# A change to a kernel

A Trainium2 kernel in Tile for eight cores. Each change is traced through the code before it is run; then its result is given, and at the end why.

## The inputs

From the reference program:

~~~python
kernel_name = 'mk_prb_d1_jaxref_r4_d49618'
~~~

The reference program's inputs, by name, type and shape, before any split over the cores:

~~~text
L0_attn_x: bfloat16 [8, 1024, 256]
L0_attn_W_in: bfloat16 [256, 512]
L0_attn_b_in: bfloat16 [512]
L0_attn_conv_w: bfloat16 [256, 1, 4]
L0_attn_conv_b: bfloat16 [256]
L0_attn_W_bc: bfloat16 [256, 32]
L0_attn_b_bc: bfloat16 [32]
L0_attn_W_dt: bfloat16 [256, 256]
L0_attn_b_dt: bfloat16 [256]
L0_attn_A_log: bfloat16 [256, 16]
L0_attn_D: bfloat16 [256]
L0_attn_W_out: bfloat16 [256, 256]
L0_attn_b_out: bfloat16 [256]
L0_attn_ln_g: bfloat16 [256]
L0_attn_ln_b: bfloat16 [256]
L0_ffn_gate_w: bfloat16 [256, 8]
L0_ffn_w1: bfloat16 [8, 256, 512]
L0_ffn_b1: bfloat16 [8, 512]
L0_ffn_ln1_g: bfloat16 [8, 512]
L0_ffn_ln1_b: bfloat16 [8, 512]
L0_ffn_w2: bfloat16 [8, 512, 256]
L0_ffn_b2: bfloat16 [8, 256]
L0_ffn_ln_g: bfloat16 [256]
L0_ffn_ln_b: bfloat16 [256]
~~~

## The kernel

This version passes the check below.

~~~python
from concourse import bass, mybir
from concourse.masks import make_identity
BF = mybir.dt.bfloat16
F32 = mybir.dt.float32
I32 = mybir.dt.int32
U32 = mybir.dt.uint32
ALU = mybir.AluOpType
ACT = mybir.ActivationFunctionType
AX = mybir.AxisListType
ENG = mybir.EngineType
EPS = 1e-5
NT = 8
NS = 23
BATCHES = [list(range(0, 6)), list(range(6, 12)), list(range(12, 18)), list(range(18, 23))]
LOOK = 12
def input_shard_spec():
    e8 = ("core_a", "core_b", "hbm")
    return {"L0_attn_x": (e8, None, None), "L0_ffn_w1": (e8, None, None), "L0_ffn_w2": (e8, None, None)}
def sync_dep(tc, a, b):
    tc.add_manual_dep(a.ins, b.ins.name, mybir.DependencyInfo(mybir.DependencyClass.Sync, mybir.DependencyReason.DATA), reason="dram rows")
def kernel(tc, ins, outs):
    nc = tc.nc
    V, S, G, T = nc.vector, nc.scalar, nc.gpsimd, nc.tensor
    dma = nc.sync.dma_start
    i_ = lambda n: ins["L0_" + n]
    with (
        tc.sbuf_pool(name="const", bufs=1) as cp,
        tc.sbuf_pool(name="work", bufs=1) as wp,
        tc.psum_pool(name="psum", bufs=1) as pp,
        tc.tile_pool(name="dram", bufs=1, space=bass.MemoryType.DRAM) as dp,
        tc.manual_schedule(engines={ENG.Activation, ENG.PE, ENG.DVE, ENG.Pool}),
    ):
        banks = [pp.tile([128, 512], F32, name=f"bank{i}") for i in range(4)]
        turn = [0]
        def view(b, off, shape, dt):
            n = 1
            for d in shape[1:]:
                n *= d
            cols = n if dt == F32 else n // 2
            a = banks[b][:, off:off + cols]
            if dt != F32:
                a = a.bitcast(dt)
            if len(shape) == 3:
                a = a.rearrange("p (a b) -> p a b", a=shape[1])
            elif len(shape) == 4:
                a = a.rearrange("p (a b c) -> p a b c", a=shape[1], b=shape[2])
            return a
        def pm(shape, dt, name):
            turn[0] += 1
            return view(turn[0] % 4, 0, shape, dt)
        halves = [0]
        def ph2(shape, dt):
            halves[0] += 1
            h = halves[0] % 8
            return view(h // 2, 256 * (h % 2), shape, dt)
        def spin(n):
            for _ in range(n):
                T.matmul(banks[0][:], fill[:, 0:128], fill[:], start=True, stop=True)
        ident = cp.tile([128, 128], BF, name="ident")
        make_identity(nc, ident[:])
        eps_c = cp.tile([128, 1], F32, name="eps_c")
        V.memset(eps_c[:], EPS)
        ones = cp.tile([128, 128], BF, name="ones")
        V.memset(ones[:], 1.0)
        fill = cp.tile([128, 512], BF, name="fill")
        V.memset(fill[:], 0.0)
        spin(13)
        x_sb = cp.tile([128, NT, 256], BF, name="x_sb", tag="x_sb")
        xv = i_("attn_x")[0].rearrange("(k p) d -> p k d", p=128)
        w_in = cp.tile([128, 2, 512], BF, name="w_in")
        dma(out=x_sb[:, 0:2, :], in_=xv[:, 0:2, :])
        dma(out=x_sb[:, 2:4, :], in_=xv[:, 2:4, :])
        cw = cp.tile([128, 2, 4], BF, name="cw")
        dma(out=cw[:], in_=i_("attn_conv_w")[:, 0, :].rearrange("(k p) j -> p k j", p=128))
        dma(out=w_in[:], in_=i_("attn_W_in")[:, :].rearrange("(k p) o -> p k o", p=128))
        a_log = cp.tile([128, 2, 16], BF, name="a_log")
        dma(out=a_log[:], in_=i_("attn_A_log")[:, :].rearrange("(k p) n -> p k n", p=128))
        cv = cp.tile([128, 10], BF, name="cv")
        for nm, a, b in (("attn_b_in", 0, 4), ("attn_conv_b", 4, 6), ("attn_b_dt", 6, 8), ("attn_D", 8, 10)):
            dma(out=cv[:, a:b], in_=i_(nm)[:].rearrange("(k p) -> p k", p=128))
        w1o = cp.tile([128, 2, 512], BF, name="w1o", tag="w1o")
        dma(out=w1o[:], in_=i_("ffn_w1")[0].rearrange("(k p) h -> p k h", p=128))
        dma(out=x_sb[:, 4:8, :], in_=xv[:, 4:8, :])
        w2o = cp.tile([128, 4, 256], BF, name="w2o", tag="w2o")
        dma(out=w2o[:], in_=i_("ffn_w2")[0].rearrange("(k p) d -> p k d", p=128))
        w_bc = cp.tile([128, 2, 32], BF, name="w_bc")
        dma(out=w_bc[:], in_=i_("attn_W_bc")[:, :].rearrange("(k p) o -> p k o", p=128))
        w_dt = cp.tile([128, 2, 256], BF, name="w_dt")
        dma(out=w_dt[:], in_=i_("attn_W_dt")[:, :].rearrange("(k p) o -> p k o", p=128))
        gate_w = cp.tile([128, 2, 8], BF, name="gate_w")
        dma(out=gate_w[:], in_=i_("ffn_gate_w")[:, :].rearrange("(k p) o -> p k o", p=128))
        b_bcc = cp.tile([16, 1], BF, name="b_bcc")
        dma(out=b_bcc[:], in_=i_("attn_b_bc")[16:32].unsqueeze(1))
        b_bcr = cp.tile([128, 32], BF, name="b_bcr")
        V.memset(b_bcr[:], 0.0)
        dma(out=b_bcr[0:1, :], in_=i_("attn_b_bc")[:].unsqueeze(0))
        pid = nc.sync.partition_id()
        gown = cp.tile([128, 512], BF, name="gown")
        dma(out=gown[:], in_=i_("ffn_ln1_g")[bass.ds(pid, 1), :].rearrange("o h -> (o h)").partition_broadcast(128))
        b1row = cp.tile([128, 512], BF, name="b1row")
        dma(out=b1row[:], in_=i_("ffn_b1")[bass.ds(pid, 1), :].rearrange("o h -> (o h)").partition_broadcast(128))
        b1col = cp.tile([128, 4], BF, name="b1col")
        dma(out=b1col[:], in_=i_("ffn_b1")[bass.ds(pid, 1), :].rearrange("o (j p) -> p (o j)", p=128))
        zt = cp.tile([128, 256], BF, name="zt")
        V.memset(zt[:], 0.0)
        xs_d = dp.tile([NS * 128, 256], BF, name="xs_d")
        ys_d = dp.tile([NS * 128, 256], BF, name="ys_d")
        dma(out=xs_d[:, :].rearrange("(j p) d -> p j d", p=128), in_=zt[:].unsqueeze(1).to_broadcast([128, NS, 256]))
        b1e = cp.tile([8, 512], BF, name="b1e")
        dma(out=b1e[:], in_=i_("ffn_b1")[:, :])
        g1e = cp.tile([8, 512], BF, name="g1e")
        dma(out=g1e[:], in_=i_("ffn_ln1_g")[:, :])
        brows = cp.tile([128, 8, 512], BF, name="brows", tag="brows")
        b2e = cp.tile([128, 256], BF, name="b2e")
        V.memset(b2e[:], 0.0)
        b_outr = cp.tile([128, 256], BF, name="b_outr")
        V.memset(b_outr[:], 0.0)
        cwf = cp.tile([128, 2, 4], F32, name="cwf")
        G.tensor_copy(cwf[:], cw[:])
        dconv = cp.tile([128, 2, 4, 128], BF, name="dconv")
        for h in range(2):
            for j in range(4):
                G.tensor_scalar(dconv[:, h, j, :], ident[:], cwf[:, h, j:j + 1], None, op0=ALU.mult)
        cvf = cp.tile([128, 10], F32, name="cvf")
        G.tensor_copy(cvf[:], cv[:])
        b_in, conv_b, b_dt, dvec = cvf[:, 0:4], cvf[:, 4:6], cvf[:, 6:8], cvf[:, 8:10]
        b_bccf = cp.tile([16, 1], F32, name="b_bccf")
        G.tensor_copy(b_bccf[:], b_bcc[:])
        xs = cp.tile([128, 2, 1027], BF, name="xs", tag="xs")
        V.memset(xs[:, :, 0:3], 0.0)
        mhalf = cp.tile([128, 8], F32, name="mhalf")
        V.memset(mhalf[:], -0.5)
        e2s = [cp.tile([128, 128], BF, name=f"e2_{i}") for i in range(6)]
        for e2 in e2s:
            V.memset(e2[:], 0.0)
            V.memset(e2[:, 0:1], 1.0)
        mv = cp.tile([128, NT, 2], F32, name="mv")
        xn = cp.tile([128, NT, 256], BF, name="xn")
        xnT = cp.tile([128, 2, 1024], BF, name="xnT", tag="xnT")
        rstd0 = cp.tile([128, NT], F32, name="rstd0")
        sts = {}
        def ln_stats(k):
            sts[k] = wp.tile([128, 6], F32, name="st", bufs=4)
            V.bn_stats(sts[k][:], x_sb[:, k, :])
        def ln_aggr(k):
            V.bn_aggr(mv[:, k, :], sts[k][:])
        def ln_sqrt(c):
            S.activation(rstd0[:, c * 4:c * 4 + 4], mv[:, c * 4:c * 4 + 4, 1], ACT.Sqrt, bias=eps_c[:])
        def ln_pow(c):
            r = rstd0[:, c * 4:c * 4 + 4]
            G.tensor_scalar(r, mv[:, c * 4:c * 4 + 4, 1], EPS, None, op0=ALU.add)
            G.tensor_tensor(r, r, mhalf[:, 0:4], op=ALU.pow)
        def ln_apply(c):
            for k in range(c * 4, c * 4 + 4):
                V.tensor_scalar(xn[:, k, :], x_sb[:, k, :], mv[:, k, 0:1], rstd0[:, k:k + 1], op0=ALU.subtract, op1=ALU.mult)
        def x_trans(c, kp, act):
            pt = pm([128, 2, 2, 128], BF, "pt")
            for kk in range(2):
                k = c * 4 + kp * 2 + kk
                for h in range(2):
                    T.transpose(pt[:, h, kk, :], xn[:, k, h * 128:(h + 1) * 128], ident[:])
            k0 = c * 4 + kp * 2
            o, p = xnT[:, :, k0 * 128:(k0 + 2) * 128], pt[:].rearrange("p h k t -> p h (k t)")
            S.activation(o, p, ACT.Identity) if act else V.tensor_copy(o, p)
        CS = [slice(0, 512), slice(512, 1024)]
        gate = cp.tile([128, 2, 1024], BF, name="gate")
        xc = cp.tile([128, 2, 1024], BF, name="xc")
        dt = cp.tile([128, 2, 1024], BF, name="dt")
        u = cp.tile([128, 2, 1024], BF, name="u", tag="u")
        uT = cp.tile([128, NT, 256], BF, name="uT")
        btok = cp.tile([128, NT, 16], F32, name="btok")
        cT = cp.tile([16, 1024], BF, name="cT")
        c_d = dp.tile([16, 1024], BF, name="c_d")
        cbc = {}
        def in_proj(c, o):
            p = pm([128, 512], F32, "pin")
            for k in range(2):
                T.matmul(p[:], w_in[:, k, o * 128:(o + 1) * 128], xnT[:, k, CS[c]], start=k == 0, stop=k == 1)
            return p
        def ssm_in(c, h, act):
            p = in_proj(c, h)
            o = xs[:, h, 3 + c * 512:3 + (c + 1) * 512]
            if act:
                S.activation(o, p[:], ACT.Identity, bias=b_in[:, h:h + 1])
            else:
                V.tensor_scalar(o, p[:], b_in[:, h:h + 1], None, op0=ALU.add)
        def conv(c, h):
            p = pm([128, 512], F32, "pcv")
            for j in range(4):
                T.matmul(p[:], dconv[:, h, j, :], xs[:, h, c * 512 + j:c * 512 + j + 512], start=j == 0, stop=j == 3)
            S.activation(xc[:, h, CS[c]], p[:], ACT.Silu, bias=conv_b[:, h:h + 1])
        def gate_in(c, o):
            p = in_proj(c, 2 + o)
            S.activation(gate[:, o, CS[c]], p[:], ACT.Silu, bias=b_in[:, 2 + o:3 + o])
        def c_proj(c, act):
            sl = CS[c]
            p = pm([128, 512], F32, "pct")
            for k in range(2):
                T.matmul(p[:16, :], w_bc[:, k, 16:32], xc[:, k, sl], start=k == 0, stop=k == 1)
            if act:
                S.activation(cT[:, sl], p[:16, :], ACT.Identity, bias=b_bccf[:, 0:1])
            else:
                V.tensor_scalar(cT[:, sl], p[:16, :], b_bccf[:, 0:1], None, op0=ALU.add)
            dma(out=c_d[:, sl], in_=cT[:, sl])
        def c_bcast(c, q):
            t = wp.tile([128, 4, 512], BF, name="cbc", bufs=4)
            dma(out=t[:], in_=c_d[q * 4:q * 4 + 4, CS[c]].partition_broadcast(128))
            cbc[c, q] = t
        def b_proj(c):
            pb = pm([128, 4, 16], F32, "pb")
            for k in range(4):
                tk = slice(c * 512 + k * 128, c * 512 + (k + 1) * 128)
                for kk in range(2):
                    T.matmul(pb[:, k, :], xc[:, kk, tk], w_bc[:, kk, 0:16], start=kk == 0, stop=False)
                T.matmul(pb[:, k, :], ones[:], b_bcr[:, 0:16], start=False, stop=True)
            V.tensor_copy(btok[:, c * 4:c * 4 + 4, :], pb[:])
        def dt_proj(c, h):
            sl = CS[c]
            p = pm([128, 512], F32, "pdt")
            for k in range(2):
                T.matmul(p[:], w_dt[:, k, h * 128:(h + 1) * 128], xc[:, k, sl], start=k == 0, stop=k == 1)
            S.activation(dt[:, h, sl], p[:], ACT.Softplus, bias=b_dt[:, h:h + 1])
        def u_mul(c, h):
            V.tensor_tensor(u[:, h, CS[c]], dt[:, h, CS[c]], xc[:, h, CS[c]], op=ALU.mult)
        def u_trans(c, kp, act):
            pt = pm([128, 2, 2, 128], BF, "ptu")
            for h in range(2):
                for kk in range(2):
                    k = c * 4 + kp * 2 + kk
                    T.transpose(pt[:, kk, h, :], u[:, h, k * 128:(k + 1) * 128], ident[:])
            k0 = c * 4 + kp * 2
            o, p = uT[:, k0:k0 + 2, :], pt[:].rearrange("p k h t -> p k (h t)")
            S.activation(o, p, ACT.Identity) if act else V.tensor_copy(o, p)
        lst = cp.tile([128, 128], BF, name="lst")
        iota8 = cp.tile([128, 8], F32, name="iota8")
        iotas = cp.tile([1, NS], F32, name="iotas")
        dD = cp.tile([128, 2, 128], BF, name="dD")
        def consts():
            G.affine_select(out=lst[:], in_=ones[:], compare_op=ALU.is_gt, fill=0.0, base=0, pattern=[[1, 128]], channel_multiplier=-1)
            G.iota(iota8[:], [[1, 8]], base=0, channel_multiplier=0, allow_small_or_imprecise_dtypes=True)
            G.iota(iotas[:], [[1, NS]], base=0, channel_multiplier=0, allow_small_or_imprecise_dtypes=True)
        w_out = cp.tile([128, 2, 256], BF, name="w_out")
        def bcast(name, n):
            t = cp.tile([128, n], BF, name="bc_" + name)
            dma(out=t[:], in_=i_(name)[:].partition_broadcast(128))
            return t
        late = {}
        def late_loads():
            dma(out=b2e[:8, :], in_=i_("ffn_b2")[:, :])
            dma(out=brows[1:2], in_=i_("ffn_ln1_b")[:, :].unsqueeze(0))
            dma(out=w_out[:], in_=i_("attn_W_out")[:, :].rearrange("(k p) o -> p k o", p=128))
            dma(out=b_outr[0:1, :], in_=i_("attn_b_out")[:].unsqueeze(0))
            for n in ("attn_ln_g", "attn_ln_b", "ffn_ln_g", "ffn_ln_b"):
                late[n] = bcast(n, 256)
        def expert_biases():
            b1s = cp.tile([8, 2], F32, name="b1s")
            b2s = b1s
            V.tensor_reduce(b1s[:, 0:1], b1e[:], axis=AX.X, op=ALU.add)
            V.tensor_scalar(b1s[:, 0:1], b1s[:, 0:1], 1.0 / 512, None, op0=ALU.mult)
            V.tensor_scalar(b1e[:], b1e[:], b1s[:, 0:1], None, op0=ALU.subtract)
            V.tensor_reduce(b2s[:, 1:2], b2e[:8], axis=AX.X, op=ALU.add)
            V.tensor_scalar(b2s[:, 1:2], b2s[:, 1:2], 1.0 / 256, None, op0=ALU.mult)
            V.tensor_scalar(b2e[:8], b2e[:8], b2s[:, 1:2], None, op0=ALU.subtract)
            V.tensor_tensor(g1e[:], g1e[:], b1e[:], op=ALU.mult)
            b1_d = dp.tile([8, 512], BF, name="b1_d")
            dma(out=b1_d[:], in_=g1e[:])
            dma(out=brows[0:1], in_=b1_d[:].unsqueeze(0))
        def out_weights():
            wos = cp.tile([128, 2], F32, name="wos")
            V.tensor_reduce(wos[:], w_out[:], axis=AX.X, op=ALU.add)
            V.tensor_scalar(wos[:], wos[:], 1.0 / 256, None, op0=ALU.mult)
            for k in range(2):
                V.tensor_scalar(w_out[:, k, :], w_out[:, k, :], wos[:, k:k + 1], None, op0=ALU.subtract)
            bos = cp.tile([1, 1], F32, name="bos")
            V.tensor_reduce(bos[:], b_outr[0:1, :], axis=AX.X, op=ALU.add)
            V.tensor_scalar(bos[:], bos[:], 1.0 / 256, None, op0=ALU.mult)
            V.tensor_scalar(b_outr[0:1, :], b_outr[0:1, :], bos[:, 0:1], None, op0=ALU.subtract)
        xb = cp.tile([128, NT, 256], BF, name="xb")
        def residual():
            beb = cp.tile([128, 256], BF, name="beb")
            V.tensor_tensor(beb[:], late["attn_ln_b"][:], late["ffn_ln_b"][:], op=ALU.add)
            V.tensor_tensor(xb[:], x_sb[:], beb[:].unsqueeze(1).to_broadcast([128, NT, 256]), op=ALU.add)
        m8 = cp.tile([128, NT, 8], F32, name="m8")
        ix = cp.tile([128, NT, 8], U32, name="ix")
        ixf = cp.tile([128, NT, 2], F32, name="ixf")
        oh = cp.tile([128, NT * 2, 8], F32, name="oh")
        ohv = oh[:].rearrange("p (k s) e -> p k s e", s=2)
        mask = cp.tile([128, 9, 8], BF, name="mask")
        mf = mask[:].rearrange("p k e -> p (k e)")
        cum = cp.tile([128, 9, 8], F32, name="cum")
        pr = cp.tile([128, NT, 2, 8], F32, name="pr")
        pos = cp.tile([128, NT, 2], U32, name="pos")
        eti = cp.tile([1, NS], I32, name="eti")
        wts = cp.tile([128, NT, 2], F32, name="wts")
        combb = cp.tile([128, NT, 8], BF, name="combb")
        combT = cp.tile([128, NT, 128], BF, name="combT")
        def route_top():
            V.memset(mask[:, 8, :], 0.0)
            for k in range(NT):
                V.max(m8[:, k, :], lg[:, k, :])
            for k in range(NT):
                V.max_index(ix[:, k, :], m8[:, k, :], lg[:, k, :])
        def route_mask():
            V.tensor_copy(ixf[:], ix[:, :, 0:2])
            V.tensor_tensor(oh[:], iota8[:].unsqueeze(1).to_broadcast([128, NT * 2, 8]), ixf[:].rearrange("p k s -> p (k s)").unsqueeze(2).to_broadcast([128, NT * 2, 8]), op=ALU.is_equal)
            V.tensor_tensor(mask[:, 0:8, :], ohv[:, :, 0, :], ohv[:, :, 1, :], op=ALU.add)
        def route_count():
            pc = pm([128, 9, 8], F32, "pc")
            pcf = pc[:].rearrange("p k e -> p (k e)")
            T.matmul(pcf, lst[:], mf, start=True, stop=False, skip_group_check=True)
            for s in range(1, 9):
                T.matmul(pcf[:, s * 8:72], ones[:], mf[:, 0:72 - s * 8], start=False, stop=s == 8, skip_group_check=True)
            V.tensor_copy(cum[:], pc[:])
        def route_pos():
            ti = cp.tile([128, 8], I32, name="ti")
            V.tensor_scalar(ti[:], cum[:, 8, :], 127.0, None, op0=ALU.add)
            V.tensor_scalar(ti[:], ti[:], 7, None, op0=ALU.logical_shift_right)
            tf = cp.tile([128, 8], F32, name="tf")
            V.tensor_copy(tf[:], ti[:])
            one8 = cp.tile([128, 8], F32, name="one8")
            V.memset(one8[:], 1.0)
            tinc = cp.tile([128, 8], F32, name="tinc")
            V.tensor_tensor_scan(tinc[:], one8[:], tf[:], 0.0, op0=ALU.mult, op1=ALU.add)
            base = cp.tile([128, 8], F32, name="base")
            V.tensor_tensor(base[:], tinc[:], tf[:], op=ALU.subtract)
            V.tensor_scalar(base[:], base[:], 128.0, None, op0=ALU.mult)
            V.tensor_tensor(cum[:, 0:8, :], cum[:, 0:8, :], base[:].unsqueeze(1).to_broadcast([128, 8, 8]), op=ALU.add)
            V.tensor_tensor(pr[:], ohv, cum[:, 0:8, :].unsqueeze(2).to_broadcast([128, 8, 2, 8]), op=ALU.mult)
            posf = cp.tile([128, NT, 2], F32, name="posf")
            V.tensor_reduce(posf[:], pr[:], axis=AX.X, op=ALU.add)
            V.tensor_copy(pos[:], posf[:])
            late["tinc"] = tinc
        def route_tiles():
            cmp = cp.tile([1, NS, 8], F32, name="cmp")
            V.tensor_tensor(cmp[:], late["tinc"][0:1, :].unsqueeze(1).to_broadcast([1, NS, 8]), iotas[:].unsqueeze(2).to_broadcast([1, NS, 8]), op=ALU.is_le)
            etf = cp.tile([1, NS], F32, name="etf")
            V.tensor_reduce(etf[:], cmp[:], axis=AX.X, op=ALU.add)
            V.tensor_scalar(eti[:], etf[:], 7.0, None, op0=ALU.min)
        def route_w1():
            V.tensor_tensor(wts[:, :, 1], m8[:, :, 1], m8[:, :, 0], op=ALU.subtract)
            S.activation(wts[:, :, 1], wts[:, :, 1], ACT.Exp)
        def route_w2():
            V.tensor_scalar(wts[:, :, 0], wts[:, :, 1], 1.0, None, op0=ALU.add)
            V.reciprocal(wts[:, :, 0], wts[:, :, 0])
            V.tensor_tensor(wts[:, :, 1], wts[:, :, 1], wts[:, :, 0], op=ALU.mult)
            V.tensor_tensor(pr[:], ohv, wts[:].unsqueeze(3).to_broadcast([128, NT, 2, 8]), op=ALU.mult)
            V.tensor_tensor(combb[:], pr[:, :, 0, :], pr[:, :, 1, :], op=ALU.add)
            V.memset(combT[:], 0.0)
        def route_comb():
            ptc = pm([128, NT, 128], BF, "ptc")
            for k in range(NT):
                T.transpose(ptc[:8, k, :], combb[:, k, :], ident[:])
            S.activation(combT[:8], ptc[:8], ACT.Identity)
        scat = []
        def scatter(k):
            for s in range(2):
                ii = G.indirect_dma_start(out=xs_d[:, :], out_offset=bass.IndirectOffsetOnAxis(ap=pos[:, k, s:s + 1], axis=0), in_=xn[:, k, :], in_offset=None)
                if scat:
                    tc.declare_no_dep(ii.ins, group="scat", reason="rows are distinct")
                tc.add_to_no_dep_group("scat", ii.ins)
                scat.append(ii)
        xg = []
        def load_slots(b):
            tl = BATCHES[b]
            t = cp.tile([128, len(tl), 258], BF, name=f"xg{b}")
            G.memset(t[:, :, 256:257], 1.0)
            ld = dma(out=t[:, :, 0:256], in_=xs_d[tl[0] * 128:(tl[-1] + 1) * 128, :].rearrange("(j p) d -> p j d", p=128))
            for sc in scat:
                sync_dep(tc, ld, sc)
            xg.append(t)
        pay = cp.tile([128, 516 + 2048], BF, name="pay", tag="pay")
        mview = pay[:, 0:516].rearrange("p (k d) -> p k d", k=2)
        w1g = pay[:, 516:1540].rearrange("p (k h) -> p k h", k=2)
        w2c = pay[:, 1540:2564].rearrange("p (k d) -> p k d", k=4)
        w1c = cp.tile([128, 2, 512], BF, name="w1c")
        w1T = cp.tile([128, 4, 256], BF, name="w1T")
        rs = cp.tile([128, 8], F32, name="rs")
        b1cc = cp.tile([128, 4], BF, name="b1cc")
        sqj = wp.tile([128, 512], BF, name="sqj", bufs=1)
        def w1_sums():
            for k in range(2):
                S.activation(sqj[:], w1o[:, k, :], ACT.Identity, scale=1.0 / 512, accum_out=rs[:, k:k + 1])
        def w2_sums():
            for k in range(4):
                S.activation(sqj[:, 0:256], w2o[:, k, :], ACT.Identity, scale=1.0 / 256, accum_out=rs[:, 2 + k:3 + k])
        def b1_sums():
            S.activation(sqj[:], b1row[:], ACT.Identity, scale=-1.0 / 512, accum_out=rs[:, 6:7])
            S.activation(sqj[:], b1row[:], ACT.Square, bias=rs[:, 6:7], accum_out=rs[:, 7:8])
        def w1_centre():
            for k in range(2):
                V.tensor_scalar(w1c[:, k, :], w1o[:, k, :], rs[:, k:k + 1], None, op0=ALU.subtract)
        def w_fold():
            for k in range(2):
                V.tensor_tensor(w1g[:, k, :], w1c[:, k, :], gown[:], op=ALU.mult)
            for k in range(4):
                V.tensor_scalar(w2c[:, k, :], w2o[:, k, :], rs[:, 2 + k:3 + k], None, op0=ALU.subtract)
        def m_trans():
            V.tensor_scalar(b1cc[:], b1col[:], rs[:, 6:7], None, op0=ALU.add)
            V.memset(mview[:, :, 257:258], 0.0)
            V.tensor_scalar(mview[:, 0, 257:258], rs[:, 7:8], 1.0 / (512 * 128), None, op0=ALU.mult)
            pt = pm([128, 4, 256], BF, "pwt")
            for j in range(4):
                for k in range(2):
                    T.transpose(pt[:, j, k * 128:(k + 1) * 128], w1c[:, k, j * 128:(j + 1) * 128], ident[:])
            S.activation(w1T[:], pt[:], ACT.Identity)
        def m_mul():
            for k in range(2):
                p = pm([128, 256], F32, "pM")
                pv = pm([128, 2], F32, "pv")
                for j in range(4):
                    T.matmul(p[:], w1T[:, j, k * 128:(k + 1) * 128], w1T[:, j, :], start=j == 0, stop=j == 3)
                for j in range(4):
                    T.matmul(pv[:, 0:1], w1T[:, j, k * 128:(k + 1) * 128], b1cc[:, j:j + 1], start=j == 0, stop=j == 3)
                S.activation(mview[:, k, 0:256], p[:], ACT.Identity, scale=1.0 / 512)
                S.activation(mview[:, k, 256:257], pv[:, 0:1], ACT.Identity, scale=2.0 / 512)
        pg_ = {}
        def gating():
            pg = pm([128, NT, 8], F32, "pg")
            for k in range(NT):
                for kk in range(2):
                    T.matmul(pg[:, k, :], xnT[:, kk, k * 128:(k + 1) * 128], gate_w[:, kk, :], start=kk == 0, stop=kk == 1)
            pg_[0] = pg
        lg = cp.tile([128, NT, 8], F32, name="lg")
        aneg = cp.tile([128, 2, 16], F32, name="aneg")
        junk = cp.tile([128, 1], F32, name="junk")
        S.activation(aneg[:], a_log[:], ACT.Exp)
        for k in range(4):
            ln_stats(k)
        for k in range(4):
            ln_aggr(k)
        ln_sqrt(0)
        S.activation(junk[:], eps_c[:], ACT.Silu)
        V.reciprocal(rstd0[:, 0:4], rstd0[:, 0:4])
        ln_apply(0)
        x_trans(0, 0, False)
        x_trans(0, 1, True)
        spin(2)
        w1_sums()
        V.tensor_scalar(aneg[:], aneg[:], -1.0, None, op0=ALU.mult)
        ln_stats(4)
        ssm_in(0, 0, False)
        ssm_in(0, 1, True)
        spin(1)
        w2_sums()
        for k in range(5, 8):
            ln_stats(k)
        for k in range(4, 8):
            ln_aggr(k)
        ln_pow(1)
        conv(0, 0)
        conv(0, 1)
        w1_centre()
        ln_apply(1)
        spin(1)
        dt_proj(0, 0)
        dt_proj(0, 1)
        c_proj(0, False)
        c_bcast(0, 0)
        b_proj(0)
        x_trans(1, 0, False)
        u_mul(0, 0)
        u_mul(0, 1)
        u_trans(0, 0, False)
        x_trans(1, 1, False)
        u_trans(0, 1, False)
        G.memset(brows[:], 0.0)
        consts()
        walls = [cp.tile([128, 8, n], BF, name=f"wall{q}", tag=f"wall{q}") for q, n in enumerate((516, 1024, 1024))]
        wm, wg, w2 = walls
        gather = tc.collective(replica_groups=[list(range(8))], shared_outs=[w[:] for w in walls], sems=3)
        def w_gather(q, cc):
            o = pay[:, (0, 516, 1540)[q]:(516, 1540, 2564)[q]]
            cc.remote_dma_broadcast_einops(walls[q][:], o, remote_sem=cc.sems[q], repeat="R p f -> S p R f")
            cc.wait_inc(cc.sems[q], 16, acquire=[walls[q][:]])
        state = {}
        def st_a1(i):
            b, j = i // 6, i % 6
            if j == 0:
                state["ss", b] = wp.tile([128, 6], F32, name="ss", bufs=2)
            e = T.value_load(eti[0:1, i:i + 1], min_val=0, max_val=7)
            state["e", i] = e
            x = xg[b][:, j, :]
            pt = view(0, 257, [128, 2, 128], BF) if i % 2 else view(1, 384, [128, 2, 128], BF)
            for k in range(2):
                T.transpose(pt[:, k, :], x[:, k * 128:(k + 1) * 128], ident[:])
            xt = wp.tile([128, 2, 128], BF, name="xt", bufs=3)
            S.activation(xt[:], pt[:], ACT.Identity)
            state["xt", i] = xt
        def st_a2(i):
            b, j = i // 6, i % 6
            e, xt = state["e", i], state["xt", i]
            ph = view(0, 0, [128, 257], F32)
            for k in range(2):
                T.matmul(ph[:], xt[:, k, :], wm[:, bass.ds(e, 1), k * 258:k * 258 + 257], start=k == 0, stop=False)
            T.matmul(ph[:, 256:257], ones[:], wm[:, bass.ds(e, 1), 257:258], start=False, stop=True)
            state["ph", i] = ph
        def st_a3(i):
            b, j = i // 6, i % 6
            ph = state["ph", i]
            sq = wp.tile([128, 257], BF, name="sq", bufs=1)
            V.scalar_tensor_tensor(sq[:], ph[:], 1.0, xg[b][:, j, 0:257], op0=ALU.mult, op1=ALU.mult, accum_out=state["ss", b][:, j:j + 1])
        def st_r(b, q):
            lo, hi = 3 * q, min(3 * q + 3, len(BATCHES[b]))
            if q == 0:
                state["t", b] = wp.tile([128, 6], F32, name="mt", bufs=2)
                state["r", b] = wp.tile([128, 6], F32, name="mr", bufs=2)
            t, r = state["t", b], state["r", b]
            G.tensor_scalar(t[:, lo:hi], state["ss", b][:, lo:hi], EPS, None, op0=ALU.add)
            G.tensor_tensor(r[:, lo:hi], t[:, lo:hi], mhalf[:, lo:hi], op=ALU.pow)
            for j in range(lo, hi):
                G.tensor_tensor(e2s[j][:, 1:2], t[:, j:j + 1], r[:, j:j + 1], op=ALU.mult)
        def st_b(i):
            b, j = i // 6, i % 6
            dg = wp.tile([128, 128], BF, name="dg", bufs=2)
            V.tensor_scalar(dg[:], ident[:], state["r", b][:, j:j + 1], None, op0=ALU.mult)
            x = xg[b][:, j, :]
            px = view(1, 0, [128, 3, 128], F32)
            for k in range(2):
                T.matmul(px[:, k, :], x[:, k * 128:(k + 1) * 128], dg[:], start=True, stop=True)
            T.matmul(px[:, 2, :], e2s[j][:], dg[:], start=True, stop=True)
            xst = wp.tile([128, 3, 128], BF, name="xst", bufs=6)
            S.activation(xst[:], px[:], ACT.Identity)
            state["xst", i] = xst
        def st_c1(i):
            e, xst = state["e", i], state["xst", i]
            pt = view(2, 0, [128, 4, 128], F32)
            for j in range(4):
                hj = slice(j * 128, (j + 1) * 128)
                for k in range(2):
                    T.matmul(pt[:, j, :], wg[:, bass.ds(e, 1), k * 512 + j * 128:k * 512 + (j + 1) * 128], xst[:, k, :], start=k == 0, stop=False)
                T.matmul(pt[:, j, :], brows[:, bass.ds(e, 1), hj], xst[:, 2, :], start=False, stop=True)
            gl = wp.tile([128, 4, 128], BF, name="gl", bufs=2)
            S.activation(gl[:], pt[:], ACT.Gelu)
            state["gl", i] = gl
        def st_c2(i):
            e, gl = state["e", i], state["gl", i]
            py_ = view(3, 256 * (i % 2), [128, 256], F32)
            for j in range(4):
                T.matmul(py_[:], gl[:, j, :], w2[:, bass.ds(e, 1), j * 256:(j + 1) * 256], start=j == 0, stop=j == 3)
            state["py", i] = py_
        def st_c3(i):
            ye = wp.tile([128, 256], BF, name="ye", bufs=3)
            S.activation(ye[:], state["py", i][:], ACT.Identity)
            dma(out=ys_d[i * 128:(i + 1) * 128, :], in_=ye[:])
        ob = cp.tile([128, NT, 256], BF, name="ob", tag="pay")
        def norm1(p):
            sq = wp.tile([128, 256], BF, name="sqn", bufs=2)
            ss = wp.tile([128, 1], F32, name="ssn", bufs=4)
            S.activation(sq[:], p[:], ACT.Square, scale=1.0 / 16, accum_out=ss[:])
            t = wp.tile([128, 1], F32, name="tn", bufs=4)
            r = wp.tile([128, 1], F32, name="rn", bufs=4)
            G.tensor_scalar(t[:], ss[:], EPS, None, op0=ALU.add)
            G.tensor_tensor(r[:], t[:], mhalf[:, 0:1], op=ALU.pow)
            return r
        def norm2(p, r, gb, k, out):
            o = wp.tile([128, 256], BF, name="o", bufs=2)
            V.scalar_tensor_tensor(o[:], p[:], r[:], gb[:], op0=ALU.mult, op1=ALU.mult)
            V.tensor_tensor(out[:, k, :], xb[:, k, :], o[:], op=ALU.add)
        def moe_get(k):
            yg_ = []
            for s in range(2):
                t = wp.tile([128, 256], BF, name="yge", bufs=6)
                G.indirect_dma_start(out=t[:], out_offset=None, in_=ys_d[:, :], in_offset=bass.IndirectOffsetOnAxis(ap=pos[:, k, s:s + 1], axis=0))
                yg_.append(t)
            state["yg", k] = yg_
        def moe_mm(k):
            p = ph2([128, 256], F32)
            T.matmul(p[:], combT[:, k, :], b2e[:], start=True, stop=False)
            T.matmul(p[:], ident[:], xn[:, k, :], start=False, stop=False)
            for s in range(2):
                dg = wp.tile([128, 128], BF, name="dgw", bufs=3)
                V.tensor_scalar(dg[:], ident[:], wts[:, k, s:s + 1], None, op0=ALU.mult)
                T.matmul(p[:], dg[:], state["yg", k][s][:], start=False, stop=s == 1)
            state["mo", k] = (p, norm1(p))
        def moe_fin(k, out):
            p, r = state["mo", k]
            norm2(p, r, late["ffn_ln_g"], k, out)
        def mam_mm(k):
            tk = slice(k * 128, (k + 1) * 128)
            p = ph2([128, 256], F32)
            for h in range(2):
                T.matmul(p[:], yg[:, h, tk], w_out[:, h, :], start=h == 0, stop=False)
            T.matmul(p[:], ones[:], b_outr[:], start=False, stop=False)
            T.matmul(p[:], ident[:], xn[:, k, :], start=False, stop=True)
            state["ma", k] = (p, norm1(p))
        def mam_fin(k, out):
            p, r = state["ma", k]
            norm2(p, r, late["attn_ln_g"], k, out)
        steps = [(c, h, n) for c in range(2) for n in range(16) for h in range(2)]
        hend = cp.tile([128, 2, 16], F32, name="hend")
        yg = cp.tile([128, 2, 1024], BF, name="yg")
        bd, dAs, pys, pbs, hss, hcs = {}, {}, {}, {}, {}, {}
        plan = {}
        def at(j, f, *a):
            plan.setdefault(j, []).append((f, a))
        def do_exp(j):
            c, h, n = steps[j]
            dA = wp.tile([128, 512], BF, name="dA", bufs=LOOK + 2)
            S.activation(dA[:], dt[:, h, CS[c]], ACT.Exp, scale=aneg[:, h, n:n + 1])
            dAs[j] = dA
        def do_bd(c, n):
            t = wp.tile([128, 4, 128], BF, name="bdiag", bufs=5)
            G.affine_select(out=t[:], in_=btok[:, c * 4:c * 4 + 4, n:n + 1].to_broadcast([128, 4, 128]), compare_op=ALU.is_equal, fill=0.0, base=0, pattern=[[0, 4], [-1, 128]], channel_multiplier=1)
            bd[c, n] = t
        def do_b(j):
            c, h, n = steps[j]
            p = pp.tile([128, 512], F32, name="bps", bufs=2)
            for k in range(4):
                T.matmul(p[:, k * 128:(k + 1) * 128], uT[:, c * 4 + k, h * 128:(h + 1) * 128], bd[c, n][:, k, :], start=True, stop=True)
            pbs[j] = p
        def do_scan(j):
            c, h, n = steps[j]
            hs = wp.tile([128, 512], BF, name="hs", bufs=6)
            V.tensor_tensor_scan(hs[:], dAs[j][:], pbs[j][:], 0.0 if c == 0 else hend[:, h, n:n + 1], op0=ALU.mult, op1=ALU.add)
            hss[j] = hs
        def do_c(j):
            c, h, n = steps[j]
            hc = wp.tile([128, 512], BF, name="hc", bufs=4)
            eng = V if j in DVEC else G
            eng.tensor_tensor(hc[:], hss[j][:], cbc[c, n // 4][:, n % 4, :], op=ALU.mult)
            hcs[j] = hc
            if c == 0:
                G.tensor_copy(hend[:, h, n:n + 1], hss[j][:, 511:512])
        def do_y(j):
            c, h, n = steps[j]
            if n == 0:
                pys[c, h] = pp.tile([128, 512], F32, name="y", bufs=2)
                T.matmul(pys[c, h][:], dD[:, h, :], xc[:, h, CS[c]], start=True, stop=False)
            py = pys[c, h]
            T.matmul(py[:], ident[:], hcs[j][:], start=False, stop=n == 15)
            if n == 15:
                V.tensor_tensor(yg[:, h, CS[c]], py[:], gate[:, h, CS[c]], op=ALU.mult)
        DVEC = set(range(0, 11)) | set(range(49, 64))
        at(0, gating)
        at(0, lambda: V.tensor_copy(lg[:], pg_[0][:]))
        at(0, route_top)
        at(0, route_mask)
        at(0, route_count)
        at(0, route_pos)
        at(2, b1_sums)
        at(3, m_trans)
        at(5, m_mul)
        at(7, w_fold)
        at(3, late_loads)
        for k in range(8):
            at(2 + (k * 3) // 4, scatter, k)
        at(9, lambda: [load_slots(b) for b in range(4)])
        at(4, route_tiles)
        at(2, c_bcast, 0, 1)
        at(4, c_bcast, 0, 2)
        at(5, c_bcast, 0, 3)
        at(4, ssm_in, 1, 0, True)
        at(5, ssm_in, 1, 1, True)
        at(6, conv, 1, 0)
        at(6, conv, 1, 1)
        at(7, gate_in, 0, 0)
        at(7, gate_in, 0, 1)
        at(8, gate_in, 1, 0)
        at(8, gate_in, 1, 1)
        at(8, dt_proj, 1, 0)
        at(8, dt_proj, 1, 1)
        at(9, c_proj, 1, True)
        at(9, b_proj, 1)
        at(9, u_mul, 1, 0)
        at(9, u_mul, 1, 1)
        at(10, u_trans, 1, 0, True)
        at(10, u_trans, 1, 1, True)
        at(10, expert_biases)
        at(33, out_weights)
        at(34, residual)
        at(35, route_w1)
        at(36, route_w2)
        at(48, route_comb)
        for q in range(4):
            at(18 + 3 * q, c_bcast, 1, q)
        WIN = {5, 6, 7, 8}
        for b, tl in enumerate(BATCHES):
            s0 = 12 + 9 * b
            for q, i in enumerate(tl):
                at(s0 + q, st_a1, i)
                at(s0 + 1 + q, st_a2, i)
                at(s0 + 2 + q, st_a3, i)
                at(s0 + 6 + q // 3 * 2 + q % 3 // 2, st_b, i)
                at(s0 + 7 + q, st_c1, i)
                at(s0 + 8 + q, st_c2, i)
                at(s0 + 9 + q, st_c3, i)
            at(s0 + 5, st_r, b, 0)
            at(s0 + 1 + len(tl), st_r, b, 1)
            WIN |= set(range(s0 + 7, s0 + 7 + len(tl)))
        early = [st_c3, st_a3]
        order = [st_c3, st_a3, st_c2, st_a2, st_r, st_b, st_a1, 0, 0, 0, st_c1]
        for k in range(4):
            at(50 + k // 2, mam_mm, k)
            at(51 + k // 2, mam_fin, k, xb)
        for k in range(NT):
            a = 52 + k
            at(a, moe_get, k)
            at(a + 3, moe_mm, k)
            at(a + 4, moe_fin, k, ob if k < 4 else xb)
        for n in range(2):
            do_bd(0, n)
        def d_diag():
            for h in range(2):
                G.tensor_scalar(dD[:, h, :], ident[:], dvec[:, h:h + 1], None, op0=ALU.mult)
        at(0, d_diag)
        opened = {}
        def open_gather():
            opened["g"] = gather.__enter__()
        def close_gather():
            gather.__exit__(None, None, None)
        at(6, open_gather)
        at(7, lambda: w_gather(0, opened["g"]))
        at(13, lambda: w_gather(1, opened["g"]))
        at(14, lambda: w_gather(2, opened["g"]))
        at(14, close_gather)
        every = []
        def open_send():
            every.extend(cp.tile([128, 8, 512], BF, name=f"every{q}", tag=("wall0", "wall1", "wall2", "brows")[q]) for q in range(4))
            opened["s"] = tc.collective(replica_groups=[list(range(8))], shared_outs=[t[:] for t in every], sems=4)
            opened["f"] = opened["s"].__enter__()
        def send(q):
            opened["f"].remote_dma_broadcast_einops(every[q][:], ob[:, 2 * q:2 * q + 2, :].rearrange("p k d -> p (k d)"), remote_sem=opened["f"].sems[q], repeat="R p f -> S p R f")
            opened["f"].wait_inc(opened["f"].sems[q], 16, acquire=[every[q][:]])
            for k in range(2):
                t0 = (2 * q + k) * 128
                dma(out=outs[0][:, t0:t0 + 128, :].rearrange("r p d -> p r d"), in_=every[q][:, :, k * 256:(k + 1) * 256])
        at(56, open_send)
        at(60, send, 0)
        at(62, send, 1)
        ne = 0
        while ne < 3:
            do_exp(ne)
            ne += 1
        do_b(0)
        for j in range(64 + 6):
            lim = 0
            while j < 64 and ne < 64 and (ne <= j + 1 or (ne < j + LOOK and lim < (4 if j > 10 else 2) and j not in WIN)):
                do_exp(ne)
                ne += 1
                lim += 1
            todo = sorted(plan.get(j, ()), key=lambda fa: order.index(fa[0]) if fa[0] in order else 9)
            for f, a in todo:
                if f in early:
                    f(*a)
            if j + 1 < 64:
                do_b(j + 1)
            if j < 64:
                do_scan(j)
            if 2 <= j < 66:
                do_c(j - 2)
            nb = j // 2 + 2
            if j % 2 == 0 and nb < 32:
                do_bd(nb // 16, nb % 16)
            if 4 <= j < 68:
                do_y(j - 4)
            for f, a in todo:
                if f not in early:
                    f(*a)
        for j in range(64 + 6, 80):
            for f, a in plan.get(j, ()):
                f(*a)
        for k in range(4, 8):
            mam_mm(k)
            if k > 4:
                mam_fin(k - 1, ob)
                if k == 6:
                    send(2)
        mam_fin(7, ob)
        send(3)
        opened["s"].__exit__(None, None, None)
~~~

## The check

Each version is built for the chip and then run in the instruction-level simulator with its race detector on. The run must end, and the outputs must be finite and agree with the reference within bounds. A version can fail by a data race, a semaphore race, a deadlock, NaN or inf, wrong values, a read of memory that it has not written, or a refusal by the build. The simulator fills memory that was never written with NaN and refuses most reads of bytes that still belong to an earlier tile. Tile gives a tile its slot at its first write; tiles of one tag take their slots in the order in which the code first writes them, while other ready work may be reordered; a deadlock over slots is found when the kernel is built.

## Change 1, to the kernel above

~~~diff
--- before.py
+++ after.py
@@ -78,11 +78,12 @@
         cv = cp.tile([128, 10], BF, name="cv")
         for nm, a, b in (("attn_b_in", 0, 4), ("attn_conv_b", 4, 6), ("attn_b_dt", 6, 8), ("attn_D", 8, 10)):
             dma(out=cv[:, a:b], in_=i_(nm)[:].rearrange("(k p) -> p k", p=128))
-        w1o = cp.tile([128, 2, 512], BF, name="w1o", tag="w1o")
-        dma(out=w1o[:], in_=i_("ffn_w1")[0].rearrange("(k p) h -> p k h", p=128))
+        wraw = cp.tile([128, 4096], BF, name="wraw", tag="wraw")
+        w1o = wraw[:, 0:1024].rearrange("p (k h) -> p k h", k=2)
+        dma(out=w1o, in_=i_("ffn_w1")[0].rearrange("(k p) h -> p k h", p=128))
         dma(out=x_sb[:, 4:8, :], in_=xv[:, 4:8, :])
-        w2o = cp.tile([128, 4, 256], BF, name="w2o", tag="w2o")
-        dma(out=w2o[:], in_=i_("ffn_w2")[0].rearrange("(k p) d -> p k d", p=128))
+        w2o = wraw[:, 1024:2048].rearrange("p (k d) -> p k d", k=4)
+        dma(out=w2o, in_=i_("ffn_w2")[0].rearrange("(k p) d -> p k d", p=128))
         w_bc = cp.tile([128, 2, 32], BF, name="w_bc")
         dma(out=w_bc[:], in_=i_("attn_W_bc")[:, :].rearrange("(k p) o -> p k o", p=128))
         w_dt = cp.tile([128, 2, 256], BF, name="w_dt")
@@ -106,11 +107,17 @@
         xs_d = dp.tile([NS * 128, 256], BF, name="xs_d")
         ys_d = dp.tile([NS * 128, 256], BF, name="ys_d")
         dma(out=xs_d[:, :].rearrange("(j p) d -> p j d", p=128), in_=zt[:].unsqueeze(1).to_broadcast([128, NS, 256]))
+        b1_d = dp.tile([8, 2, 512], BF, name="b1_d")
         b1e = cp.tile([8, 512], BF, name="b1e")
         dma(out=b1e[:], in_=i_("ffn_b1")[:, :])
         g1e = cp.tile([8, 512], BF, name="g1e")
         dma(out=g1e[:], in_=i_("ffn_ln1_g")[:, :])
-        brows = cp.tile([128, 8, 512], BF, name="brows", tag="brows")
+        l1e = cp.tile([8, 512], BF, name="l1e")
+        dma(out=l1e[:], in_=i_("ffn_ln1_b")[:, :])
+        dma(out=b1_d[:, 1, :], in_=l1e[:])
+        brow = [cp.tile([128, 512], BF, name=f"brow{q}") for q in range(3)]
+        for t in brow:
+            G.memset(t[:], 0.0)
         b2e = cp.tile([128, 256], BF, name="b2e")
         V.memset(b2e[:], 0.0)
         b_outr = cp.tile([128, 256], BF, name="b_outr")
@@ -247,7 +254,6 @@
         late = {}
         def late_loads():
             dma(out=b2e[:8, :], in_=i_("ffn_b2")[:, :])
-            dma(out=brows[1:2], in_=i_("ffn_ln1_b")[:, :].unsqueeze(0))
             dma(out=w_out[:], in_=i_("attn_W_out")[:, :].rearrange("(k p) o -> p k o", p=128))
             dma(out=b_outr[0:1, :], in_=i_("attn_b_out")[:].unsqueeze(0))
             for n in ("attn_ln_g", "attn_ln_b", "ffn_ln_g", "ffn_ln_b"):
@@ -262,9 +268,7 @@
             V.tensor_scalar(b2s[:, 1:2], b2s[:, 1:2], 1.0 / 256, None, op0=ALU.mult)
             V.tensor_scalar(b2e[:8], b2e[:8], b2s[:, 1:2], None, op0=ALU.subtract)
             V.tensor_tensor(g1e[:], g1e[:], b1e[:], op=ALU.mult)
-            b1_d = dp.tile([8, 512], BF, name="b1_d")
-            dma(out=b1_d[:], in_=g1e[:])
-            dma(out=brows[0:1], in_=b1_d[:].unsqueeze(0))
+            dma(out=b1_d[:, 0, :], in_=g1e[:])
         def out_weights():
             wos = cp.tile([128, 2], F32, name="wos")
             V.tensor_reduce(wos[:], w_out[:], axis=AX.X, op=ALU.add)
@@ -372,8 +376,8 @@
         mview = pay[:, 0:516].rearrange("p (k d) -> p k d", k=2)
         w1g = pay[:, 516:1540].rearrange("p (k h) -> p k h", k=2)
         w2c = pay[:, 1540:2564].rearrange("p (k d) -> p k d", k=4)
-        w1c = cp.tile([128, 2, 512], BF, name="w1c")
-        w1T = cp.tile([128, 4, 256], BF, name="w1T")
+        w1c = wraw[:, 2048:3072].rearrange("p (k h) -> p k h", k=2)
+        w1T = wraw[:, 3072:4096].rearrange("p (j d) -> p j d", j=4)
         rs = cp.tile([128, 8], F32, name="rs")
         b1cc = cp.tile([128, 4], BF, name="b1cc")
         sqj = wp.tile([128, 512], BF, name="sqj", bufs=1)
@@ -402,7 +406,7 @@
             for j in range(4):
                 for k in range(2):
                     T.transpose(pt[:, j, k * 128:(k + 1) * 128], w1c[:, k, j * 128:(j + 1) * 128], ident[:])
-            S.activation(w1T[:], pt[:], ACT.Identity)
+            S.activation(w1T, pt[:], ACT.Identity)
         def m_mul():
             for k in range(2):
                 p = pm([128, 256], F32, "pM")
@@ -451,6 +455,7 @@
         conv(0, 1)
         w1_centre()
         ln_apply(1)
+        w_fold()
         spin(1)
         dt_proj(0, 0)
         dt_proj(0, 1)
@@ -463,24 +468,31 @@
         u_trans(0, 0, False)
         x_trans(1, 1, False)
         u_trans(0, 1, False)
-        G.memset(brows[:], 0.0)
         consts()
-        walls = [cp.tile([128, 8, n], BF, name=f"wall{q}", tag=f"wall{q}") for q, n in enumerate((516, 1024, 1024))]
-        wm, wg, w2 = walls
-        gather = tc.collective(replica_groups=[list(range(8))], shared_outs=[w[:] for w in walls], sems=3)
+        WC = ((0, 516), (516, 2564))
+        walls = [dp.tile([8, 128, b - a], BF, name=f"wall{q}") for q, (a, b) in enumerate(WC)]
+        gather = tc.collective(replica_groups=[list(range(8))], shared_outs=[w[:] for w in walls], sems=2)
         def w_gather(q, cc):
-            o = pay[:, (0, 516, 1540)[q]:(516, 1540, 2564)[q]]
-            cc.remote_dma_broadcast_einops(walls[q][:], o, remote_sem=cc.sems[q], repeat="R p f -> S p R f")
+            cc.remote_dma_broadcast_einops(walls[q][:], pay[:, WC[q][0]:WC[q][1]], remote_sem=cc.sems[q], repeat="R p f -> S R p f")
             cc.wait_inc(cc.sems[q], 16, acquire=[walls[q][:]])
         state = {}
+        def st_l1(i):
+            e = nc.sync.value_load(eti[0:1, i:i + 1], min_val=0, max_val=7)
+            t = wp.tile([128, 516], BF, name="wm", bufs=4)
+            dma(out=t[:], in_=walls[0][bass.ds(e, 1), :, :].rearrange("o p f -> p (o f)"))
+            state["e", i], state["wm", i] = e, t
+        def st_l2(i):
+            e = state["e", i]
+            t = wp.tile([128, 2048], BF, name="wgt", bufs=3)
+            dma(out=t[:], in_=walls[1][bass.ds(e, 1), :, :].rearrange("o p f -> p (o f)"))
+            dma(out=brow[i % 3][0:2, :], in_=b1_d[bass.ds(e, 1), :, :].rearrange("o r h -> r (o h)"))
+            state["wg", i] = t
         def st_a1(i):
             b, j = i // 6, i % 6
             if j == 0:
                 state["ss", b] = wp.tile([128, 6], F32, name="ss", bufs=2)
-            e = T.value_load(eti[0:1, i:i + 1], min_val=0, max_val=7)
-            state["e", i] = e
             x = xg[b][:, j, :]
-            pt = view(0, 257, [128, 2, 128], BF) if i % 2 else view(1, 384, [128, 2, 128], BF)
+            pt = view(1, 384, [128, 2, 128], BF)
             for k in range(2):
                 T.transpose(pt[:, k, :], x[:, k * 128:(k + 1) * 128], ident[:])
             xt = wp.tile([128, 2, 128], BF, name="xt", bufs=3)
@@ -488,11 +500,11 @@
             state["xt", i] = xt
         def st_a2(i):
             b, j = i // 6, i % 6
-            e, xt = state["e", i], state["xt", i]
+            wm, xt = state["wm", i], state["xt", i]
             ph = view(0, 0, [128, 257], F32)
             for k in range(2):
-                T.matmul(ph[:], xt[:, k, :], wm[:, bass.ds(e, 1), k * 258:k * 258 + 257], start=k == 0, stop=False)
-            T.matmul(ph[:, 256:257], ones[:], wm[:, bass.ds(e, 1), 257:258], start=False, stop=True)
+                T.matmul(ph[:], xt[:, k, :], wm[:, k * 258:k * 258 + 257], start=k == 0, stop=False)
+            T.matmul(ph[:, 256:257], ones[:], wm[:, 257:258], start=False, stop=True)
             state["ph", i] = ph
         def st_a3(i):
             b, j = i // 6, i % 6
@@ -522,21 +534,21 @@
             S.activation(xst[:], px[:], ACT.Identity)
             state["xst", i] = xst
         def st_c1(i):
-            e, xst = state["e", i], state["xst", i]
+            wg, xst = state["wg", i], state["xst", i]
             pt = view(2, 0, [128, 4, 128], F32)
             for j in range(4):
                 hj = slice(j * 128, (j + 1) * 128)
                 for k in range(2):
-                    T.matmul(pt[:, j, :], wg[:, bass.ds(e, 1), k * 512 + j * 128:k * 512 + (j + 1) * 128], xst[:, k, :], start=k == 0, stop=False)
-                T.matmul(pt[:, j, :], brows[:, bass.ds(e, 1), hj], xst[:, 2, :], start=False, stop=True)
+                    T.matmul(pt[:, j, :], wg[:, k * 512 + j * 128:k * 512 + (j + 1) * 128], xst[:, k, :], start=k == 0, stop=False)
+                T.matmul(pt[:, j, :], brow[i % 3][:, hj], xst[:, 2, :], start=False, stop=True)
             gl = wp.tile([128, 4, 128], BF, name="gl", bufs=2)
             S.activation(gl[:], pt[:], ACT.Gelu)
             state["gl", i] = gl
         def st_c2(i):
-            e, gl = state["e", i], state["gl", i]
-            py_ = view(3, 256 * (i % 2), [128, 256], F32)
+            wg, gl = state["wg", i], state["gl", i]
+            py_ = view(3, 0, [128, 256], F32)
             for j in range(4):
-                T.matmul(py_[:], gl[:, j, :], w2[:, bass.ds(e, 1), j * 256:(j + 1) * 256], start=j == 0, stop=j == 3)
+                T.matmul(py_[:], gl[:, j, :], wg[:, 1024 + j * 256:1024 + (j + 1) * 256], start=j == 0, stop=j == 3)
             state["py", i] = py_
         def st_c3(i):
             ye = wp.tile([128, 256], BF, name="ye", bufs=3)
@@ -640,7 +652,6 @@
         at(2, b1_sums)
         at(3, m_trans)
         at(5, m_mul)
-        at(7, w_fold)
         at(3, late_loads)
         for k in range(8):
             at(2 + (k * 3) // 4, scatter, k)
@@ -677,18 +688,20 @@
         for b, tl in enumerate(BATCHES):
             s0 = 12 + 9 * b
             for q, i in enumerate(tl):
+                at(s0 + q - 2, st_l1, i)
+                at(s0 + q + 4, st_l2, i)
                 at(s0 + q, st_a1, i)
                 at(s0 + 1 + q, st_a2, i)
                 at(s0 + 2 + q, st_a3, i)
                 at(s0 + 6 + q // 3 * 2 + q % 3 // 2, st_b, i)
                 at(s0 + 7 + q, st_c1, i)
                 at(s0 + 8 + q, st_c2, i)
-                at(s0 + 9 + q, st_c3, i)
+                at(s0 + 8 + q, st_c3, i)
             at(s0 + 5, st_r, b, 0)
             at(s0 + 1 + len(tl), st_r, b, 1)
             WIN |= set(range(s0 + 7, s0 + 7 + len(tl)))
-        early = [st_c3, st_a3]
-        order = [st_c3, st_a3, st_c2, st_a2, st_r, st_b, st_a1, 0, 0, 0, st_c1]
+        early = [st_a3]
+        order = [st_a3, st_c2, st_c3, st_a2, st_r, st_b, st_a1, 0, 0, 0, st_c1]
         for k in range(4):
             at(50 + k // 2, mam_mm, k)
             at(51 + k // 2, mam_fin, k, xb)
@@ -708,14 +721,13 @@
             opened["g"] = gather.__enter__()
         def close_gather():
             gather.__exit__(None, None, None)
-        at(6, open_gather)
-        at(7, lambda: w_gather(0, opened["g"]))
-        at(13, lambda: w_gather(1, opened["g"]))
-        at(14, lambda: w_gather(2, opened["g"]))
-        at(14, close_gather)
+        at(1, open_gather)
+        at(2, lambda: w_gather(1, opened["g"]))
+        at(6, lambda: w_gather(0, opened["g"]))
+        at(6, close_gather)
         every = []
         def open_send():
-            every.extend(cp.tile([128, 8, 512], BF, name=f"every{q}", tag=("wall0", "wall1", "wall2", "brows")[q]) for q in range(4))
+            every.extend(cp.tile([128, 8, 512], BF, name=f"every{q}", tag="wraw" if q == 0 else f"every{q}") for q in range(4))
             opened["s"] = tc.collective(replica_groups=[list(range(8))], shared_outs=[t[:] for t in every], sems=4)
             opened["f"] = opened["s"].__enter__()
         def send(q):
~~~

### Trace

**Step 1. Hunks, in order.**
- One tile `wraw` ([128, 4096] BF, 8192 bytes per partition) replaces `w1o`, `w2o`, `w1c`, `w1T`, which become slices 0:1024, 1024:2048, 2048:3072, 3072:4096.
- `b1_d` becomes [8, 2, 512] in DRAM; `l1e` is loaded and stored to `b1_d[:, 1, :]`; `brows` becomes three tiles `brow[0..2]`, zeroed on Pool.
- `late_loads` and `expert_biases` lose the `brows` writes; the latter stores `b1_d[:, 0, :]`.
- `w_fold` moves from step 7 to the prelude.
- The gathered walls move to DRAM, two of them, `sems=2`, pattern `R p f -> S R p f`.
- New `st_l1` (tag `wm`, 4 slots) and `st_l2` (tag `wgt`, 3 slots, plus `brow[i % 3]`); the expert index moves to `nc.sync.value_load`.
- `st_a1` uses only bank 1 at 384; `st_c2` uses only bank 3 at 0; `st_c3` moves to `s0 + 8 + q`, after `st_c2`.
- The gather runs at steps 1, 2 and 6; `every0` takes tag `wraw`, the others get tags of their own.

**Step 2. Slices of `wraw`.** Does any reader meet unwritten bytes? `w1o` and `w2o` are written by their DMAs, `w1c` by `w1_centre()`, and `w1T` by `S.activation(w1T, pt[:], ...)` at step 3 before `m_mul` at 5. Sizes are 2×512, 4×256, 2×512, 4×256, each 1024. All bytes have a writer first.

**Step 3. Earlier `w_fold`.** It needs `rs[:, 0:2]` (through `w1c`), `rs[:, 2:6]`, `gown` and `w2o`. `w1_sums()`, `w2_sums()` and `w1_centre()` all precede the new call. It writes `pay` 516:2564, exactly the part sent by `w_gather(1)` at step 2. `mview` (0:516) is filled by `m_trans` at 3 and `m_mul` at 5, columns 0:256, 256 and 257 of both halves, and goes out at 6. That ordering holds.

**Step 4. Gather into DRAM.** Source is [128, 516] or [128, 2048]; destination [8, 128, n] has the rank first, matching `R p f`. Two semaphores are indexed 0 and 1, each waited for 16 with `acquire=[walls[q][:]]`. The first wall read is `st_l1(0)` at step 10, after the acquire at step 6. The Trainium skill does not say how this collective's builder treats a DRAM destination; the printed lines show no conflict.

**Step 5. Space.** Removed: walls 8 × 2564 × 2 = 41024, `brows` 8192, the four weight tiles 8192; sum 57408. Added: `wraw` 8192, `every1..3` 24576, `wm` 4 × 1032 = 4128, `wgt` 3 × 4096 = 12288, `brow` 3072, `l1e` 1024; sum 53280. It shrinks. `every0` is 8 × 512 × 2 = 8192 bytes, the size of `wraw`, whose readers end by step 7.

**Step 6. PSUM.** Does `st_a1` overlap `px`? `px` covers columns 0:384 of bank 1, the transposes 384:512. Every `px` matmul has `start=True, stop=True`, so a cleared written-bit cannot break a sum, which is the hazard the Trainium skill's PSUM page describes. `ph` sits alone in bank 0 while its three matmuls accumulate. In bank 3 each `st_c3(i)` now follows `st_c2(i)` in one step (order 1, then 2), before the next `st_c2`. No overlap is left.

**Step 7. `wm` slots.** `st_l1(i)` is at `s0 + q - 2`, the last reader `st_a2(i)` at `s0 + q + 1`. Tile i+4 loads at `s0 + q + 2`. Four slots suffice, and across batches the gap is larger.

**Step 8. `brow` order.** `st_l2(i)` is at `s0 + q + 4`, `st_c1(i)` at `s0 + q + 7`. Tile i+3 of the same batch loads at `s0 + q + 7`, the same step as `st_c1(i)`, into `brow[(i + 3) % 3]`, which is `brow[i % 3]`. Which is traced first? `order` puts `st_c1` at index 10 (after six functions past `st_a3` and three zeros); a function absent from `order`, such as `st_l2`, gets 9. So `st_l2` comes first.

By hand, batch 0, `s0 = 12`: `st_l2(0)` at 16 writes `brow[0]`; 17 writes `brow[1]`; 18 writes `brow[2]`. At 19, `st_l2(3)` writes `brow[0]` with expert of tile 3, and only then `st_c1(0)` traces its read `brow[i % 3][:, hj]`. The dependency recorded is that the read follows tile 3's write. `st_c1(0)` therefore uses the rows of tile 3's expert. Likewise tile 1 reads tile 4's and tile 2 reads tile 5's.

Tile 3: `st_c1(3)` at 22; the next write of `brow[0]` is `st_l2(6)` at 25, so it reads its own rows. Last batch, `s0 = 39`: tiles 18 and 19 read the rows of 21 and 22; tile 20 is right. In total 3+3+3+2 = 11 of 23 tiles take rows three tiles ahead. 2048 assignments over 8 experts average two or three tiles an expert, so tile i+3 mostly belongs to another expert.

**Step 9. Does that turn into a hang instead?** The weights have tile identity: `wgt` tile 3 is a fourth tile on three slots, so its DMA waits for `st_c2(0)` at step 20, which follows `st_c1(0)`, which waits for the `brow` DMA of `st_l2(3)`. That `brow` DMA is issued by the same queue after the `wgt` DMA in code. If sync kept code order, the loop would close: `wgt(3)`, `st_c2(0)`, `st_c1(0)`, `brow(3)`, `wgt(3)`. But `manual_schedule` lists Activation, PE, DVE and Pool, not SP, so ready work there may be reordered. `brow(3)` needs no slot; it needs its register, the stores to `b1_d` and the earlier accesses to `brow[0]`, so it is ready and may pass. The hang stays possible, not certain.

**Step 10. Rows themselves.** `b1_d[:, 1, :]` is stored early, `b1_d[:, 0, :]` at step 10, and the first read is at step 16; rows 2 and up are zero from `G.memset(t[:], 0.0)`. The values read in step 8 are finite and written, and ordered, so neither NaN nor a race arises from them.

**Step 11. Weighing.** The fault certain in trace order is step 8: about half of the expert tiles add another expert's bias rows before Gelu. Its size depends on `ffn_b1` and `ffn_ln1_b`, whose draws are not printed; were they zero or tiny the error could hide. The slot cycle of step 9 ranks second. The forecast is finite but wrong outputs.

Verdict before the run: it gives wrong values (chance of passing: 13 in 100).

### Result

The version deadlocked.

~~~text
concourse.bass_interp.DeadlockException: Deadlock detected!
Tile hc_1293 (needed by I-1294, InstTensorTensor from kernel.py::632) is waiting for a slot of tag 'hc' (without tag= or offset=, a tile's tag is its name) of pool 'work' (bufs=4); all of that tag's slots are held by hc_1083, hc_1120, hc_1171, hc_1233.
Tile wgt_1136 (needed by I-1137, InstDMACopy from kernel.py::487) is waiting for a slot of tag 'wgt' (without tag= or offset=, a tile's tag is its name) of pool 'work' (bufs=3); all of that tag's slots are held by wgt_1037, wgt_1069, wgt_1108.
Tile cbc_1419 (needed by I-1420, InstDMACopy from kernel.py::214) is waiting for a slot of tag 'cbc' (without tag= or offset=, a tile's tag is its name) of pool 'work' (bufs=4); all of that tag's slots are held by cbc_1106, cbc_1256, cbc_622, cbc_672.
If the tiles on a line above must be live at the same time, raise bufs= for their tag or give some of them another tag.
Core 0, ins I-1138, InstDMACopy from kernel.py::488 deadlocked waiting for instruction I-1137, InstDMACopy from kernel.py::487 to start in instruction I-1138
Core 0, ins I-1149, InstDMACopy from kernel.py::482 deadlocked waiting for instruction I-1138, InstDMACopy from kernel.py::488 to start in instruction I-1149
Core 0, ins I-1152, InstMatmult from kernel.py::543 deadlocked waiting for instruction I-1138, InstDMACopy from kernel.py::488 to complete in instruction I-1152
Core 0, ins I-1153, InstMatmult from kernel.py::542 deadlocked waiting for instruction I-1152, InstMatmult from kernel.py::543 to start in instruction I-1153
Core 0, ins I-1154, InstMatmult from kernel.py::542 deadlocked waiting for instruction I-1152, InstMatmult from kernel.py::543 to start in instruction I-1154
Core 0, ins I-1154, InstMatmult from kernel.py::542 deadlocked waiting for instruction I-1153, InstMatmult from kernel.py::542 to start in instruction I-1154
[cut]
~~~

## Trying a fix

Steps 8 and 9 found this cycle: I-1138 (line 488, the `brow` load) waits for I-1137 (`wgt_1136`, three slots held) to start, while I-1152 waits for I-1138 to complete. `st_c1` must be traced before same-step `st_l2`, which mends both hang and wrong rows.

~~~diff
--- before.py
+++ after.py
@@ -702,5 +702,5 @@
             WIN |= set(range(s0 + 7, s0 + 7 + len(tl)))
         early = [st_a3]
-        order = [st_a3, st_c2, st_c3, st_a2, st_r, st_b, st_a1, 0, 0, 0, st_c1]
+        order = [st_a3, st_c2, st_c3, st_a2, st_r, st_b, st_a1, 0, 0, 0, st_c1, st_l2]
         for k in range(4):
             at(50 + k // 2, mam_mm, k)
~~~

At step 19 `st_c1(0)` now reads `brow[0]` before `st_l2(3)` rewrites it. `wgt` tile 3 waits only for `st_c2(0)` at step 20, which no longer needs that load. `st_c1(3)` comes at 22, so its data can arrive; later `wm` loads also have slack. No space or count changes. The DRAM gather and the live index registers remain the main risks that the deadlock could have hidden, so a pass is likely. Chance of passing: 80 in 100.

The patched version passed the check.

The run confirms that tracing `st_c1` before the same step's `st_l2` ends the deadlock, and that the outputs agree; the patched version was not run on a chip. The patch cures the fault and keeps the whole change. It gives up that `st_l2` is traced ahead of `st_c1` within a step. Moving `st_l2` to `s0 + q + 5` would by the code also open the cycle.

## Why change 1 failed

The rule, from the message and the code: where a queue keeps its order, a load waiting for a slot may not stand in it before a load that the slot's last reader depends on. Before the change no weight or bias row was reloaded per tile: `wg`, `w2` and `brows` held all eight experts in SBUF, so `st_c1` and `st_c2` waited for no load queued behind one that needed a rotating slot.

On a chip. The build stops while the instructions are being ordered, so no program exists and nothing reaches a chip.

The trace in hindsight. Step 9 went wrong. It wrote the whole cycle and then left it as only possible, because `manual_schedule` does not list SP. Permission to reorder was taken as a likely escape, without asking what order the two adjacent `dma` calls in `st_l2` would keep. The message shows that they kept it.

The build settles slots before any value is computed, so a cycle found there comes ahead of wrong values, and step 11's ranking falls with it.

Step 8's trace order and its count of 11 tiles hold; its wrong rows would have been met only once the build succeeded. The patched version does not have that fault either: `st_l2(i + 3)` is traced after `st_c1(i)` in the same step.

To carry over. When a prefetch function issues two loads on one queue, one into a rotating tag and one into a buffer reused by hand, check at the step where the slots run out that the buffer's old reader is traced before the buffer's new load, and that the slot's last reader depends on neither of them. Do not count on the second load passing the blocked first one.
